# A change to a kernel

A Trainium2 kernel in raw Bass. Each change is traced through the code before it is run; then its result is given, and at the end why.

## The inputs

From the reference program:

~~~python
kernel_name = 'mk_adj_ffn_d2_adj_r2_b4b8c9'
~~~

The reference program's inputs, by name, type and shape:

~~~text
x: float32 [4096, 256]
adj: float32 [4096, 4096]
L0_gnn_W: float32 [256, 256]
L0_gnn_b: float32 [256]
L0_ffn_Wg: float32 [256, 8]
L0_ffn_bg: float32 [8]
L0_ffn_W1: float32 [8, 256, 1024]
L0_ffn_b1: float32 [8, 1024]
L0_ffn_W2: float32 [8, 1024, 256]
L0_ffn_b2: float32 [8, 256]
L1_gnn_W: float32 [256, 256]
L1_gnn_b: float32 [256]
~~~

## The kernel

This version passes the check below. Parts that the changes do not touch are left out, as marked.

~~~python
import concourse.bass as bass
from concourse import mybir
P = 128
T = 4096
NT = T // P
D = 256
DC = D // P
F = 1024
FC = F // P
E = 8
G = 8
NG = NT // G
# ... lines 13 to 27 left out
WS = 64.0
# ... lines 29 to 39 left out
W2_UNIT0 = E * DC
# ... lines 41 to 44 left out
ROW = D + E
# ... lines 46 to 52 left out
    def __init__(self, eng, sem, base=0):
        self.eng, self.sem, self.base, self.n = eng, sem, base, 0
# ... lines 55 to 59 left out
    def link(self, ins):
        self.did(ins)
        self.wait()
def program(nc, x, adjT, W0, b0, Wg, bg, W1, b1t, W2, b2, WL, bL, identity, upper, out):
    ln_rows = nc.dram_tensor("ln_rows", [T + P, ROW], F32, kind="Internal").ap()
# ... lines 65 to 84 left out
    before = keep("before", [P, P], F32)
    ones = keep("ones", [P, P], F32)
    before16 = keep("before16", [P, P], F16)
    ones16 = keep("ones16", [P, P], F16)
    zeros16 = keep("zeros16", [P, P], F16)
# ... lines 90 to 93 left out
    xg = keep("xg", [P, NT, E], F32)
# ... lines 95 to 132 left out
    root_warm = keep("root_warm", [P, 1], F32)
# ... lines 134 to 140 left out
    agg = work("agg", [P, NT, D], F32)
    AFTER_AGG = work.at
    HALF_UNIT = 512
    w1_flat = experts[:, 0:W2_UNIT0, :, :].rearrange("p u h (k f) -> p (u h k) f", f=HALF_UNIT)
# ... lines 145 to 151 left out
    pb = [nc.alloc_psum_tensor(f"bank{i}", [P, 512], F32) for i in range(8)]
    sems = {}
    def sem(name):
        if name not in sems:
            sems[name] = nc.alloc_semaphore(name)
        return sems[name]
# ... lines 158 to 161 left out
    def norm_root(a, tag, turn):
        a.wait_ge(sem(tag + "var_ready"), turn + 1)
        a.activation(std[:, :], mv[:, :, 1], ACT.Sqrt, bias=eps_col[:, 0:1]).then_inc(sem(tag + "std_ready"), 1)
# ... lines 165 to 171 left out
    def keep_busy(pe, bank, n):
        for _ in range(n):
# ... lines 174 to 176 left out
    w = Region(W_AT + W2_UNIT0 * 4096, X_AT)
# ... lines 178 to 191 left out
    mv0 = w("mv0", [P, NT, 2], F32)
    norm0 = [w(f"norm0{i}", [P, NT], F32) for i in range(5)]
    SHARED_AT = w.at
    unit_f = [w(f"unit_f{i}", [P, 1024], F32) for i in range(2)]
    w_f = w("w_f", [P, 2, DC, D], F32)
    w0_end = w("w0_end", [P, D], F32)
    wg_sb = w("wg_sb", [P, DC, E], F32)
    wg_end = w("wg_end", [P, E], F32)
    wgx = w("wgx", [P, DC, E], F32)
# ... lines 201 to 208 stand in the diff
    xn8 = w("xn8", [P, G, D], F32)
    w = Region(SUM_AT, SUMS_END)
    row_hot = [w(f"row_hot{i}", [P, HOTS, P], F16) for i in range(2)]
    blk_hot = [w(f"blk_hot{i}", [P, HOTS, BLOCKS], F16) for i in range(2)]
    chosen16 = [w(f"chosen16{k}", [P, NT, E], F16) for k in range(2)]
    mix = w("mix", [P, NT, E], F32)
    running = w("running", [P, NT + 1, E], F32)
    best = [w(f"best{k}", [P, NT], F32) for k in range(2)]
    nearest = w("nearest", [P, NT], F32)
# ... lines 218 to 242 left out
    weights = [(ident[:, :], identity),
               (w_f[:, 0, :, :], W0.rearrange("(c p) n -> p c n", p=P)),
               (w_f[:, 1, :, :], WL.rearrange("(c p) n -> p c n", p=P)),
# ... lines 246 to 252 left out
    x_v = x.rearrange("(n p) d -> p n d", p=P)
# ... lines 254 to 258 left out
    LAST = D - 1
    BIG = 3.0e38
    UNIT_AT = {}
    for s, at in ((0, range(12, 30, 12)), (1, range(4, 30, 4)), (2, range(4, 30, 4))):
        for j in at:
            UNIT_AT[s, j] = len(UNIT_AT)
    assert len(UNIT_AT) == W2_UNIT0 and NS == 4 and RING == G
    def unit_out(u, h):
        return w1_v[:, u, h, :, :]
    def unit_in(t):
        return unit_f[t][:, :].rearrange("p (h f) -> p h f", h=2)
    def middle_stage(u):
        return stage[(u - W2_UNIT0) % MIDDLE_RING]
# ... lines 272 to 275 left out
    def over_tiles(ap):
        return ap.unsqueeze(1).broadcast_to([P, NT, E])
    def over_experts(ap):
        return ap.unsqueeze(2).broadcast_to([P, NT, E])
    AHEAD = 4
    w = Region(WORK_AT, LATE_AT)
    rows = w("rows", [P, SR, ROW], F32)
    rows_end = w.at
    warm_row = Region(WORK_AT + 8192, LATE_AT)("warm_row", [P, D], F32)
    first_tokens = keep("first_tokens", [P, AHEAD * SR], I32)
    def gather(pool, indices, at):
        for r in range(SR):
# ... lines 288 to 314 stand in the diff
            def store_x1(g):
                sp.wait_ge(sem("x1_ready"), (g + 1) * G)
                sp.dma_start(x_rows[g * G * P:(g + 1) * G * P, :].rearrange("(n p) d -> p n d", p=P), agg[:, g * G:(g + 1) * G, :]
                             ).then_inc(sem("x1_stored"), 16)
            def store_rows(g):
                sp.wait_ge(sem("rows_lo_ready"), (g + 1) * G)
                k = g * G - NT // 2
                sp.dma_start(ln_rows[g * G * P:(g + 1) * G * P, 0:D].rearrange("(n p) d -> p n d", p=P), rows_late[:, k:k + G, :].bitcast(F32)
                             ).then_inc(sem("late_stored"), 16)
            def load_middle_unit(u):
                k = u - W2_UNIT0
                if k >= MIDDLE_RING:
                    sp.wait_ge(sem("middle_lo"), k - MIDDLE_RING + 1)
                sp.dma_start(middle_stage(u)[:, :].rearrange("p (f d) -> p f d", d=D), W2_u[k]
                             ).then_inc(sem(f"middle_loaded{k % MIDDLE_RING}"), 16)
            for k in range(4):
                sp.wait_ge(sem("adj_used"), 3 * NT + 29 + k + RING)
                sp.wait_ge(sem("deg_ready"), 3 * NT + 29 + k + RING)
                load_middle_unit(W2_UNIT0 + k)
            for g in range(2):
                store_x1(g)
            for k in range(4, 6):
                load_middle_unit(W2_UNIT0 + k)
            store_x1(2)
            for k in range(6, 8):
                load_middle_unit(W2_UNIT0 + k)
            store_rows(2)
            store_x1(3)
            for k in range(8, 10):
                load_middle_unit(W2_UNIT0 + k)
            store_rows(3)
            for k in range(2):
                sp.wait_ge(sem(f"early_stored{k}"), 16 * (NT // 8))
            for k in range(UNITS - LATE_UNIT0):
                sp.dma_start(late_stage[k][:, :].rearrange("p (f d) -> p f d", d=D), W2_u[LATE_UNIT0 - W2_UNIT0 + k]
                             ).then_inc(sem("late_loaded"), 16)
            for u in range(W2_UNIT0 + 10, LATE_UNIT0):
                load_middle_unit(u)
            sp.wait_ge(sem("mix_ready"), 1)
            sp.dma_start(ln_rows[0:T, D:ROW].rearrange("(n p) d -> p n d", p=P), mix[:, :, :]
                         ).then_inc(sem("mix_stored"), 16)
            sp.wait_ge(sem("x1_stored"), 16 * NG)
            sp.wait_ge(sem("late_stored"), 16 * 2)
# ... lines 358 to 367 stand in the diff
            pool.iota(val_i[:, 0:NT // 2], [[P, NT // 2]], base=-T // 2, channel_multiplier=1).then_inc(sem("numbers_set"), 1)
            pool.iota(val_i[:, NT // 2:NT], [[P, NT // 2]], base=1, channel_multiplier=1).then_inc(sem("numbers_set"), 1)
            pool.iota(count_i[:, :], [[1, P]], base=0, channel_multiplier=0).then_inc(sem("numbers_set"), 1)
            pool.iota(step16_i[:, :], [[1, 16]], base=0, channel_multiplier=0).then_inc(sem("numbers_set"), 1)
            pool.iota(spare_i[:, :], [[1, 1]], base=T // 2, channel_multiplier=1).then_inc(sem("numbers_set"), 1)
            pool.iota(slots_i[:, :], [[SLOT, 2 * MAX_PAIRS]], base=0, channel_multiplier=0).then_inc(sem("numbers_set"), 1)
            def split_row(n):
# ... lines 375 to 380 stand in the diff
            pool.wait_ge(sem("weights_loaded"), 16 * len(weights))
            pool.wait_ge(sem("ones_set"), 6)
            pool.tensor_copy(w0s[:, 0, DC - 1, D:D + 1], ident[:, LAST % P:LAST % P + 1]).then_inc(sem("pick_set"), 1)
# ... lines 384 to 390 stand in the diff
                k = 2 * m % G
                pool.dma_start(x_ring[:, k:k + 2, :], x_v[:, 2 * m:2 * m + 2, :]).then_inc(sem(f"x_again{m % (G // 2)}"), 16)
            def low_row(n):
                pool.wait_ge(sem("rows_hi_ready"), n + 1)
                pool.tensor_tensor(place(n)[:, D:2 * D], xn8[:, n % G, :], place(n)[:, 0:D], ALU.subtract
                                   ).then_inc(sem("rows_lo_ready"), 1)
            def store_pair(n):
                pool.wait_ge(sem("rows_lo_ready"), n + 2)
# ... lines 399 to 407 stand in the diff
                low_row(n)
                if n % 2:
                    store_pair(n - 1)
                    load_x_again(G + n // 2)
            def split_middle(u):
                pool.wait_ge(sem("middle_hi"), 2 * (u - W2_UNIT0) + 2)
                pool.tensor_tensor(experts[:, u, 1, :], middle_stage(u)[:, :], experts[:, u, 0, :], ALU.subtract
                                   ).then_inc(sem("middle_lo"), 1)
            for k in range(4):
                split_middle(W2_UNIT0 + k)
            for n in range(2 * G, 3 * G):
                low_row(n)
            for k in range(4, 6):
                split_middle(W2_UNIT0 + k)
            for n in range(3 * G, NT):
                low_row(n)
            for u in range(W2_UNIT0 + 6, LATE_UNIT0):
# ... lines 425 to 428 left out
            pool.wait_ge(sem("x1_stored"), 16 * NG)
            pool.indirect_dma_start(warm_row[:, :], None, x[:, :], bass.IndirectOffsetOnAxis(ap=spare_i[:, 0:1], axis=0)
                                    ).then_inc(sem("warmed"), 16)
            pool.wait_ge(sem("mix_stored"), 16)
            pool.wait_ge(sem("tokens_ready"), 1)
            pool.tensor_copy(first_tokens[:, :], tokens[:, 0:AHEAD * SR]).then_inc(sem("token_ready"), 1)
            pool.wait_ge(sem("token_ready"), 1)
            gather(pool, first_tokens, 0)
# ... lines 437 to 443 stand in the diff
            def row_factors(g):
                at, tiles = PIECES[g]
                part = slice(at, at + tiles)
                v.wait_ge(sem(f"x_loaded{g}"), 16)
                st.wait()
                st.did(v.memset(carry[:, 0:1], 0.0))
                for n in range(at, at + tiles):
                    st.did(v.bn_stats(stats0[:, n, :], agg[:, n, :]))
# ... lines 452 to 455 left out
                v.tensor_scalar(var[:, part], mv0[:, part, 1], EPS, None, ALU.add).then_inc(sem("n0_var_ready"), 1)
                v.wait_ge(sem("n0_std_ready"), g + 1)
                st.link(v.reciprocal(r[:, part], root[:, part]))
                st.link(v.tensor_tensor(t1[:, part], r[:, part], r[:, part], ALU.mult))
                st.link(v.tensor_tensor(t2[:, part], t1[:, part], var[:, part], ALU.mult))
                st.link(v.tensor_scalar(t1[:, part], t2[:, part], -0.5, 1.5, ALU.mult, ALU.add))
                st.link(v.tensor_tensor(t2[:, part], t1[:, part], r[:, part], ALU.mult))
                st.link(v.tensor_copy(r[:, part], t2[:, part]))
            def rows(g):
                at, tiles = PIECES[g]
                for n in range(at, at + tiles):
                    if n >= XN_RING:
# ... lines 468 to 477 stand in the diff
                    v.wait_ge(sem("sum_hi_ready"), s * 4 + k + 1)
                    v.scalar_tensor_tensor(out=sum_lo[:, c, ib * HALF_SWEEP:(ib + 1) * HALF_SWEEP], in0=mine(s)[k][:, :],
                                           scalar=SUM_SCALE, in1=sum_hi[:, c, ib * HALF_SWEEP:(ib + 1) * HALF_SWEEP],
                                           op0=ALU.mult, op1=ALU.subtract).then_inc(sem("sum_lo_ready"), 1)
            def take_rows(n):
                bank = other(n // OT + 1)[n % OT % 4]
                v.wait_ge(sem("agg_ps_ready"), n + 1)
                v.tensor_copy(tail[:, n, :], bank[:, D:W0C])
                v.tensor_copy(agg[:, n, :], bank[:, 0:D]).then_inc(sem("agg_taken"), 1)
            def centre_weights():
                v.wait_ge(sem("weights_loaded"), 16 * len(weights))
                v.tensor_tensor(w_f[:, 0, :, :], w_f[:, 0, :, :], w0_end[:, :].unsqueeze(1).broadcast_to([P, DC, D]), ALU.subtract
                                ).then_inc(sem("w0_centred"), 1)
                v.tensor_copy(ident16[:, :], ident[:, :]).then_inc(sem("ident16_ready"), 1)
                v.tensor_tensor(wgx[:, :, :], wg_sb[:, :, :], wg_end[:, :].unsqueeze(1).broadcast_to([P, DC, E]), ALU.subtract
                                ).then_inc(sem("wgx_ready"), 1)
                v.wait_ge(sem("wgx_ready"), 1)
                v.tensor_scalar(wgx16[:, :, 0, :], wgx[:, :, :], WS, None, ALU.mult).then_inc(sem("wgx_ready"), 1)
                v.wait_ge(sem("wgx_ready"), 2)
                v.scalar_tensor_tensor(out=wgx16[:, :, 1, :], in0=wgx[:, :, :], scalar=WS, in1=wgx16[:, :, 0, :],
                                       op0=ALU.mult, op1=ALU.subtract).then_inc(sem("wgx_ready"), 1)
                v.wait_ge(sem("wg_sum_ready"), 1)
                v.scalar_tensor_tensor(out=wgc[:, :, :], in0=pb[7][:, 0:E].unsqueeze(1).broadcast_to([P, DC, E]), scalar=-1.0 / D,
                                       in1=wg_sb[:, :, :], op0=ALU.mult, op1=ALU.add).then_inc(sem("wgc_ready"), 1)
            def split_w0():
                for k, ws in enumerate((w0s, wLs)):
                    v.wait_ge(sem("w_hi_ready"), k + 1)
                    v.scalar_tensor_tensor(out=ws[:, 1, :, 0:D], in0=w_f[:, k, :, :], scalar=WS, in1=ws[:, 0, :, 0:D],
                                           op0=ALU.mult, op1=ALU.subtract).then_inc(sem("w_lo_ready"), 1)
            def take_w0T():
                v.wait_ge(sem("w0T_ps_ready"), 1)
                v.tensor_copy(w0T[:, :, :].rearrange("p c n -> p (c n)"), pb[7][:, :]).then_inc(sem("w0T_ready"), 1)
            def split_w0g():
                v.wait_ge(sem("w0g_ps_ready"), 1)
                w0g = pb[7][:, 0:DC * E].rearrange("p (c e) -> p c e", c=DC)
                v.tensor_scalar(w0s[:, 0, :, D + 2:W0C], w0g, WS, None, ALU.mult).then_inc(sem("w0g_ready"), 1)
                v.wait_ge(sem("w0g_ready"), 1)
                v.scalar_tensor_tensor(out=w0s[:, 1, :, D + 2:W0C], in0=w0g, scalar=WS, in1=w0s[:, 0, :, D + 2:W0C],
                                       op0=ALU.mult, op1=ALU.subtract).then_inc(sem("w0g_ready"), 1)
            def take_transposed(n):
                v.wait_ge(sem("xT_ps_ready"), n + 1)
                if n >= 2:
                    v.wait_ge(sem("xT_used"), n - 1)
                v.tensor_copy(xT[n % 2][:, :, :, :].rearrange("p h c n -> p (h c n)"), pb[4 + n % 2][:, 0:D].bitcast(F16)
# ... lines 522 to 533 stand in the diff
                for dst, src in ((val, val_i), (count16, count_i), (spare, spare_i), (before16, before)):
                    v.tensor_copy(dst[:, :], src[:, :]).then_inc(sem("numbers_taken"), 1)
                for e in range(E):
                    v.memset(rev[:, e:e + 1], float(E - e)).then_inc(sem("numbers_taken"), 1)
                    v.memset(own_at[:, e:e + 1], float(P * e)).then_inc(sem("numbers_taken"), 1)
            for g in range(len(PIECES)):
                row_factors(g)
# ... lines 541 to 566 stand in the diff
                v.wait_ge(sem("deg_ready"), RING + 3 * NT + at + tiles)
                st.link(v.tensor_reduce(dg[:, part], degp[:, :, part].rearrange("p s j -> p j s"), AX, ALU.add))
                st.link(v.tensor_scalar(dg[:, part], dg[:, part], WS * FLAG * SUM_SCALE, None, ALU.mult))
                st.link(v.reciprocal(rdeg[:, part], dg[:, part]))
            def x_pair(n):
                if n % 2 == 0:
                    m = n // 2
                    v.wait_ge(sem(f"x_again{m % (G // 2)}"), m // (G // 2) * 16 + 16)
            def add_mean(n):
                x_pair(n)
                v.scalar_tensor_tensor(out=agg[:, n, :], in0=agg[:, n, :], scalar=rdeg[:, n:n + 1], in1=x_ring[:, n % G, :],
                                       op0=ALU.mult, op1=ALU.add).then_inc(sem("x1_ready"), 1)
            def add_late_mean(n, bank):
# ... lines 580 to 583 left out
                v.scalar_tensor_tensor(out=agg[:, n, :], in0=bank[:, 0:D], scalar=rdeg[:, n:n + 1], in1=x_ring[:, n % G, :],
                                       op0=ALU.mult, op1=ALU.add).then_inc(sem("x1_ready"), 1)
            def row_stats(n):
# ... lines 587 to 589 left out
                st.did(v.bn_stats(stats[:, n % G, :], agg[:, n, :]))
            def row_roots(g, meanwhile=None):
                part = slice(g * G, (g + 1) * G)
                st.wait()
                st.did(v.memset(carry[:, 1:2], 0.0))
                for b in range(G):
                    st.did(v.bn_aggr(mv[:, b, :], stats[:, b, :]))
                st.wait()
                v.tensor_scalar(ve[:, :], mv[:, :, 1], EPS, None, ALU.add).then_inc(sem("n1_var_ready"), 1)
                if meanwhile is not None:
                    meanwhile()
                v.wait_ge(sem("n1_std_ready"), g + 1)
                st.link(v.reciprocal(rstd[:, :], std[:, :]))
                st.link(v.tensor_tensor(nt1[:, :], rstd[:, :], rstd[:, :], ALU.mult))
                st.link(v.tensor_tensor(nt2[:, :], nt1[:, :], ve[:, :], ALU.mult))
                st.link(v.tensor_scalar(nt1[:, :], nt2[:, :], -0.5, 1.5, ALU.mult, ALU.add))
                st.link(v.tensor_tensor(r1[:, part], nt1[:, :], rstd[:, :], ALU.mult))
                if g:
                    v.scalar_tensor_tensor(out=shift1[:, part], in0=mv[:, :, 0], scalar=-1.0, in1=r1[:, part],
                                           op0=ALU.mult, op1=ALU.mult).then_inc(sem("shift_ready"), 1)
            def normalise(n):
                v.tensor_scalar(xn8[:, n % G, :], agg[:, n, :], mv[:, n % G, 0:1], r1[:, n:n + 1], ALU.subtract, ALU.mult
# ... lines 612 to 618 left out
            row_roots(0)
# ... lines 620 to 626 left out
            row_roots(1)
# ... lines 628 to 634 left out
            row_roots(2)
# ... lines 636 to 642 left out
            row_roots(3)
            st = Steps(v, sem("v_route"))
            v.wait_ge(sem("numbers_taken"), 4 + 2 * E)
            v.wait_ge(sem("xg_taken"), 1)
            v.wait_ge(sem("gates_copied"), 1)
            st.link(v.tensor_tensor(logit, logit, over_experts(rdeg[:, :]), ALU.mult))
            st.link(v.tensor_tensor(logit, logit, xg[:, :, :], ALU.add))
            st.link(v.tensor_tensor(logit, logit, over_experts(r1[:, :]), ALU.mult))
            st.link(v.tensor_tensor(logit, logit, over_tiles(bg_all[:, :]), ALU.add))
            def pick(scores, best, one_hot):
                st.link(v.tensor_reduce(best, scores, AX, ALU.max))
                st.link(v.tensor_tensor(key, scores, over_experts(best), ALU.is_equal))
# ... lines 655 to 657 left out
                v.tensor_tensor(one_hot, key, over_experts(nearest[:, :]), ALU.is_equal).then_inc(sem("choice_ready"), 1)
# ... lines 659 to 664 left out
            v.tensor_tensor(gap[:, :], gap_top, best[0][:, :], ALU.subtract).then_inc(sem("gap_ready"), 1)
# ... lines 666 to 679 left out
            st.link(v.scalar_tensor_tensor(out=base[:, :], in0=end_at[:, :], scalar=float(-P), in1=need, op0=ALU.add, op1=ALU.subtract))
            st.link(v.tensor_tensor(own_lead[:, :], own_at[:, :], base[:, :], ALU.subtract))
# ... lines 682 to 701 left out
            def over_pairs(numbers):
                return numbers.unsqueeze(1).broadcast_to([P, HOTS, numbers.shape[1]])
            def over_columns(values, n, columns):
                return values[:, n:n + HOTS].unsqueeze(2).broadcast_to([P, HOTS, columns])
            BATCHES = 2 * NT // HOTS
            for q in range(BATCHES):
# ... lines 708 to 714 left out
                if q == BATCHES // 2:
# ... lines 716 to 719 left out
                    st.did(v.tensor_tensor(mix[:, :, :], chosen16[0][:, :, :], over_experts(share[1]), ALU.mult))
                    st.link(v.tensor_tensor(score, chosen16[1][:, :, :], over_experts(share[2]), ALU.mult))
# ... lines 722 to 730 left out
            st.did(v.tensor_scalar(tokens[:, BLOCKS:BLOCKS + 4 * SR], spare[:, 0:1].broadcast_to([P, 4 * SR]), float(T // 2), None, ALU.add))
            st.wait()
            v.sem_inc(sem("tokens_ready"), 1)
            st.link(v.tensor_copy(slots_f, slots_i[:, :]))
            st.link(v.tensor_tensor(past, slots_f.unsqueeze(2).broadcast_to([P, 2 * MAX_PAIRS, E]),
                                    end_at[:, :].unsqueeze(1).broadcast_to([P, 2 * MAX_PAIRS, E]), ALU.is_ge))
            st.link(v.tensor_reduce(slots_f, past, AX, ALU.add))
            st.did(v.tensor_scalar(table[:, 0:2 * MAX_PAIRS], slots_f, float(E - 1), None, ALU.min))
            st.link(v.tensor_scalar(table[:, LAST_SLOT:LAST_SLOT + 1], end_at[:, E - 1:E], -1.0, None, ALU.add))
            st.link(v.tensor_single_scalar(table[:, LAST_SLOT:LAST_SLOT + 1], table[:, LAST_SLOT:LAST_SLOT + 1],
# ... lines 741 to 749 stand in the diff
                a.wait_ge(sem("n0_var_ready"), g + 1)
                a.activation(norm0[4][:, part], norm0[0][:, part], ACT.Sqrt).then_inc(sem("n0_std_ready"), 1)
            def high_row(n):
                a.wait_ge(sem("xn_ready"), n + 1)
                a.copy(feat0[:, n, 0, 0:LAST], xn_ring[:, n % XN_RING, 0:LAST]).then_inc(sem("hid_hi_ready"), 1)
            def add_degree(s, j):
                a.wait_ge(sem(f"adj_full{j % RING}"), (s * (NT // RING) + j // RING) * 16 + 16)
                a.wait_ge(sem("deg_ready"), s * NT + j + RING)
                a.activation(spent[:, :], adj_f[j % RING][:, :], ACT.Copy, accum_out=degp[:, s, j:j + 1]
                             ).then_inc(sem("deg_ready"), 1)
                if (s, j) in UNIT_AT:
                    u = UNIT_AT[s, j]
                    a.wait_ge(sem(f"unit_loaded{u % 2}"), u // 2 * 16 + 16)
                    a.mul(unit_out(u, 0), unit_in(u % 2), WS).then_inc(sem("unit_hi"), 1)
# ... lines 764 to 771 left out
            def late_root(g):
                a.wait_ge(sem("n1_var_ready"), g + 1)
                a.activation(std[:, :], ve[:, :], ACT.Sqrt).then_inc(sem("n1_std_ready"), 1)
            def normalise(n):
                a.wait_ge(sem("shift_ready"), n // G)
                a.wait_ge(sem("rows_lo_ready"), n - G + 1)
                a.activation(xn8[:, n % G, :], agg[:, n, :], ACT.Identity, bias=shift1[:, n:n + 1], scale=r1[:, n:n + 1]
                             ).then_inc(sem("xn8_ready"), 1)
            def high_late_row(n):
                a.wait_ge(sem("xn8_ready"), n + 1)
                if 4 <= n < NT // 2:
                    a.wait_ge(sem(f"early_stored{n // 2 % 2}"), n // 4 * 16)
                if n == NT // 2:
                    a.wait_ge(sem("adj_used"), 3 * NT + 28 + RING)
                a.copy(place(n)[:, 0:D], xn8[:, n % G, :]).then_inc(sem("rows_hi_ready"), 1)
            def take_tail(n):
                a.wait_ge(sem("x1_ready"), n + 1)
# ... lines 789 to 797 stand in the diff
                next_high_rows(min(NT, 4 + j * 4 // 3), min(NT, 4 + (j + 1) * 4 // 3))
                add_degree(0, j)
                if j == 23:
                    a.wait_ge(sem("b0_loaded"), 16)
                    for k, ws in enumerate((w0s, wLs)):
                        a.mul(ws[:, 0, :, 0:D], w_f[:, k, :, :], WS).then_inc(sem("w_hi_ready"), 1)
            for s in (1, 2):
                high_sums(s - 1)
                for j in range(NT):
                    add_degree(s, j)
            high_sums(2)
            for j in range(NT):
                add_degree(3, j)
                if j in (13, 21, 30):
                    late_root((13, 21, 30).index(j))
# ... lines 813 to 818 left out
            def high_middle(u):
                k = u - W2_UNIT0
# ... lines 821 to 823 left out
                a.mul(experts[:, u, 0, :], middle_stage(u)[:, :], WS).then_inc(sem("middle_hi"), 1)
                a.mul(middle_stage(u)[:, :], middle_stage(u)[:, :], WS).then_inc(sem("middle_hi"), 1)
            for k in range(2):
                high_middle(W2_UNIT0 + k)
# ... lines 828 to 832 left out
            for k in range(2, 4):
                high_middle(W2_UNIT0 + k)
# ... lines 835 to 837 left out
            for k in range(4, 6):
                high_middle(W2_UNIT0 + k)
# ... lines 840 to 842 left out
            for k in range(6, 8):
                high_middle(W2_UNIT0 + k)
            a.wait_ge(sem("gap_ready"), 1)
            a.activation(gap_exp[:, :], gap[:, :], ACT.Exp).then_inc(sem("exp_ready"), 1)
            for u in range(W2_UNIT0 + 8, LATE_UNIT0):
                high_middle(u)
            a.wait_ge(sem("middle_lo"), LATE_UNIT0 - W2_UNIT0)
            a.wait_ge(sem("late_loaded"), 16 * (UNITS - LATE_UNIT0))
            for k in range(UNITS - LATE_UNIT0):
                a.mul(experts[:, LATE_UNIT0 + k, 0, :], late_stage[k][:, :], WS).then_inc(sem("late_hi"), 1)
        @block.tensor
        def _(pe):
            pe.sem_inc(sem("adj_used"), RING)
# ... lines 856 to 868 left out
            def rows_out(n, bank):
                k = n % OT
                project(pe, bank[:, 0:W0C], sum_hi, sum_lo, slice(k * P, (k + 1) * P), w0s, W0C).then_inc(sem("agg_ps_ready"), 1)
# ... lines 872 to 880 left out
            def gate_row(n):
# ... lines 882 to 889 left out
                last.then_inc(sem("xT_used"), 1)
            def weight_work(j):
                if j == 10:
                    pe.wait_ge(sem("weights_loaded"), 16 * len(weights))
                    for c in range(DC):
                        last = pe.matmul(pb[7][:, 0:E], ones[:, :], wg_sb[:, c, :], start=(c == 0), stop=(c == DC - 1))
                    last.then_inc(sem("wg_sum_ready"), 1)
                if j == 21:
                    pe.wait_ge(sem("b0_loaded"), 16)
                    pe.wait_ge(sem("wgc_ready"), 1)
                    for kc in range(DC):
# ... lines 901 to 913 stand in the diff
                if j == XT_FROM:
                    pe.wait_ge(sem("ident16_ready"), 1)
# ... lines 916 to 930 stand in the diff
                at = ROWS_OUT_LAST if s == NS - 1 else ROWS_OUT_AT
                for j in range(NT):
                    tile_sums(s, j)
                    if at <= j < at + OT:
                        n = (s - 1) * OT + j - at
                        if j == at:
                            pe.wait_ge(sem("w_lo_ready"), 2)
                            pe.wait_ge(sem("pick_set"), 1)
# ... lines 939 to 954 left out
            pe.matmul(pb[1][:, 0:NT * E], ones16[:, :], chosen[0], start=True, stop=False)
            pe.wait_ge(sem("choice_ready"), 2)
            pe.matmul(pb[0][:, 0:NT * E], before16[:, :], chosen[1], start=False, stop=True)
            pe.matmul(pb[1][:, 0:NT * E], ones16[:, :], chosen[1], start=False, stop=True).then_inc(sem("ranks_ready"), 1)
# ... lines 959 to 966 left out
    w.at = rows_end
# ... lines 968 to 979 left out
    with nc.Block(no_gpsimd_drain=True) as block:
        @block.sync
        def _(sp):
            sp.dma_start(b2_all[:, :, :].rearrange("p e n -> p (e n)"), b2.rearrange("(a e) n -> a (e n)", a=1).partition_broadcast(P)
                         ).then_inc(sem("b2_loaded"), 16)
            sp.wait_ge(sem("w2_parts"), UNITS - W2_UNIT0)
            for j in range(EARLY):
                sp.dma_start(adj_early[j][:, :], adj_v[j, :, 0:SWEEP]).then_inc(sem(f"adj_g_full{j}"), 16)
        @block.gpsimd
        def _(pool):
            pool.sem_inc(sem("y_free"), SR)
# ... lines 991 to 993 left out
            def landed_until(s, r):
                pool.wait_ge(sem("landed"), (s * SR + r) * 16 + 16)
                pool.sem_inc(sem("waited"), 1)
            def rows_free(s):
                pool.wait_ge(sem("rT_ps_ready"), s + 1)
                pool.wait_ge(sem("gates_taken"), s + 1)
                pool.sem_inc(sem("waited"), 1)
# ... lines 1001 to 1003 left out
            def scaled(s, r):
                pool.wait_ge(sem("y_scaled"), (s + 1) * SR + r + 1)
                pool.sem_inc(sem("waited"), 1)
# ... lines 1007 to 1013 left out
            with pool.Fori(0, last) as s:
# ... lines 1015 to 1019 left out
                pool.sem_inc(sem("y_free"), 1)
# ... lines 1021 to 1024 left out
                pool.sem_inc(sem("y_free"), 1)
# ... lines 1026 to 1030 left out
            pool.sem_inc(sem("slots_done"), 1)
        @block.tensor
        def _(pe):
# ... lines 1034 to 1047 left out
            def first_layer(s, e, q):
                pe.wait_ge(sem("act_f_ready"), s * FQ + q + 1)
                for k in range(2):
                    f = 2 * q + k
                    for mine_e, at, width in shares_of(e):
                        m = 0
                        for c in range(DC):
                            for wh, xh in ((0, 0), (0, 1), (1, 0)):
                                last = pe.matmul(pb[2 + q][:, k * SLOT + at:k * SLOT + at + width],
                                                 w1_part(mine_e * DC + (f // FQ * W2_UNIT0 + c), wh)[:, (f % FQ) * P:(f % FQ + 1) * P],
# ... lines 1058 to 1060 left out
            def second_layer(s, e, q):
                pe.wait_ge(sem("act_h_ready"), s * FQ + q + 1 + FQ)
                for k in range(2):
                    f = 2 * q + k
                    for ah, wh in ((0, 0), (0, 1), (1, 0)):
                        for r in range(SR):
                            last = pe.matmul(pb[6 + r][:, 0:D], act_h[:, ah, f, r * P:(r + 1) * P],
                                             experts[:, ds(e[r] * DC + (W2_UNIT0 + f // UH), 1), wh,
# ... lines 1069 to 1074 left out
            pe.sem_inc(sem("act_h_used"), FQ)
# ... lines 1076 to 1099 left out
            pe.sem_inc(sem("rT_ps_ready"), 1)
# ... lines 1101 to 1106 left out
        def _(a):
            a.sem_inc(sem("act_f_ready"), FQ)
            a.wait_ge(sem("cnt_ready"), 1)
            a.activation(root[:, :], root_in[:, :], ACT.Sqrt).then_inc(sem("cnt_root"), 1)
            a.activation(warm[:, :], std[:, :], ACT.Gelu)
            last_slot = a.value_load(table[0:1, LAST_SLOT:LAST_SLOT + 1], min_val=2 * T // SLOT - 1, max_val=MAX_SLOTS - 1)
            def gelus(s, e):
                for q in range(FQ):
                    a.wait_ge(sem("act_ps_ready"), s * FQ + q + 1)
                    a.wait_ge(sem("act_h_ready"), s * FQ + q + 1)
                    for k in range(2):
                        for mine_e, at, width in shares_of(e):
                            last = a.activation(act_f[q][:, k, at:at + width], pb[2 + q][:, k * SLOT + at:k * SLOT + at + width], ACT.Gelu,
                                                bias=b1_sb[:, ds(mine_e * FC + (2 * q + k), 1)], scale=1.0 / WS)
# ... lines 1121 to 1125 left out
            a.activation(root_warm[:, :], std[:, 0:1], ACT.Sqrt)
        @block.vector
        def _(v):
            v.sem_inc(sem("act_h_ready"), FQ)
            v.sem_inc(sem("y_taken"), 1)
            v.sem_inc(sem("y_scaled"), SR)
# ... lines 1132 to 1135 left out
            def split_hidden(s, q):
# ... lines 1137 to 1141 left out
                v.tensor_tensor(act_h[:, 1, 2 * q:2 * q + 2, :], act_f[q][:, :, :], hi, ALU.subtract
# ... lines 1143 to 1153 left out
            def split_late(k):
                v.wait_ge(sem("late_hi"), k + 1)
                v.scalar_tensor_tensor(out=experts[:, LATE_UNIT0 + k, 1, :], in0=late_stage[k][:, :], scalar=WS,
                                       in1=experts[:, LATE_UNIT0 + k, 0, :], op0=ALU.mult, op1=ALU.subtract
                                       ).then_inc(sem("w2_parts"), 1)
            def take_y(s):
# ... lines 1160 to 1162 left out
                for r in range(SR):
                    last = v.scalar_tensor_tensor(out=y_f[:, r, :], in0=pb[6 + r][:, 0:D], scalar=1.0 / WS,
# ... lines 1165 to 1178 left out
            def count_roots():
# ... lines 1180 to 1187 left out
                st.did(v.tensor_scalar(dinv_y[:, :], dinv[:, :], 1.0 / (YS * FLAG * SUM2_SCALE * WS), None, ALU.mult))
# ... lines 1189 to 1193 left out
            v.sem_inc(sem("w2_parts"), LATE_UNIT0 - W2_UNIT0)
# ... lines 1195 to 1219 left out
            v.sem_inc(sem("gates_taken"), 1)
# ... lines 1221 to 1257 left out
    assert sum(tiles for _, tiles in GROUPS) == NT
# ... lines 1259 to 1272 left out
    with nc.Block(no_gpsimd_drain=True) as block:
        @block.sync
        def _(sp):
            def load_x2(g):
                at, tiles = PIECES[g]
                sp.dma_start(x_sb[:, at:at + tiles, :], x2_v[:, at:at + tiles, :]).then_inc(sem(f"x_loaded{g}"), 16)
            def load_tile(s, j):
                at, tiles = GROUPS[s]
                sp.wait_ge(sem("adj_g_used"), s * NT + j + 1)
                sp.dma_start(adj_g[slot_of(s, j)][:, 0:tiles * P], adj_v[j, :, at * P:(at + tiles) * P]
                             ).then_inc(sem(f"adj_g_full{slot_of(s, j)}"), 16)
            load_x2(0)
            for g in range(1, len(PIECES)):
# ... lines 1286 to 1293 left out
            sp.wait_ge(sem("out_made"), at + tiles)
            for lo, hi in ((0, OUTPUT_LO), (OUTPUT_LO + 32, D), (OUTPUT_LO, OUTPUT_LO + 32)):
                if lo == OUTPUT_LO:
                    sp.wait_ge(sem("out_ready"), LAST_GROUP + 1)
                sp.dma_start(out_v[:, at:at + tiles, lo:hi], made[LAST_GROUP % 2][:, 0:tiles, lo:hi]).then_inc(sem("last_stored"), 16)
            sp.wait_ge(sem("last_stored"), 48)
        @block.gpsimd
        def _(pool):
# ... lines 1302 to 1312 left out
            pool.sem_inc(sem("feat_ready"), 2)
            for n in range(NT):
# ... lines 1315 to 1317 left out
                pool.tensor_tensor(feat[:, n, 1, :], scaled[:, n % 2, :], feat[:, n, 0, :], ALU.subtract
# ... lines 1319 to 1327 left out
        def _(v):
            v.sem_inc(sem("proj_ready"), 4)
            v.sem_inc(sem("x3_ready"), 2)
            def factors(st, tiles, tag, turn):
                part = slice(0, tiles)
# ... lines 1333 to 1348 left out
            def low_sums(s):
                for k in range(halves(s) * DC):
                    ib, c = k // DC, k % DC
                    v.wait_ge(sem("agg_hi_ready"), sums_before(s) + k + 1)
                    v.scalar_tensor_tensor(out=agg_lo[:, c, ib * HALF_SWEEP:(ib + 1) * HALF_SWEEP], in0=mine(s)[k][:, :],
                                           scalar=SUM2_SCALE, in1=agg_hi[:, c, ib * HALF_SWEEP:(ib + 1) * HALF_SWEEP],
                                           op0=ALU.mult, op1=ALU.subtract).then_inc(sem("agg_lo_ready"), 1)
# ... lines 1356 to 1364 left out
            def finish_rows(s, st):
                n, tiles = GROUPS[s]
                part = slice(0, tiles)
                factors(st, tiles, "n3_", s)
                for b in range(tiles):
                    st.did(v.tensor_scalar(z[:, b, :], x_sb[:, n + b, 0:LOOKED], mv[:, b, 0:1], rstd[:, b:b + 1],
                                           ALU.subtract, ALU.mult))
# ... lines 1372 to 1378 left out
                st.did(v.scalar_tensor_tensor(out=hot_s, in0=z[:, part, ALU_LO:ALU_LO + 48], scalar=0.5,
                                              in1=rank[:, :].unsqueeze(1).broadcast_to([P, tiles, 48]),
# ... lines 1381 to 1398 left out
                st.link(v.tensor_tensor(steps[:, part, :], step16[:, :].unsqueeze(1).broadcast_to([P, tiles, 16]),
                                        off[:, part].unsqueeze(2).broadcast_to([P, tiles, 16]), ALU.add))
# ... lines 1401 to 1405 left out
                st.link(v.tensor_tensor(add32[:, part, :, :], steps[:, part, :].unsqueeze(2).broadcast_to([P, tiles, 2, 16]),
                                        nib_i[:, part, :].unsqueeze(3).broadcast_to([P, tiles, 2, 16]), ALU.is_equal))
# ... lines 1408 to 1412 left out
            for g, (at, tiles) in enumerate(PIECES):
                v.wait_ge(sem(f"x_loaded{g}"), 32)
# ... lines 1415 to 1421 left out
                for k in range(tiles):
                    v.wait_ge(sem("feat_ready"), at + k + 1)
                    v.tensor_scalar(scaled[:, (at + k) % 2, :], x_sb[:, at + k, :], mv[:, k, 0:1], scale[:, k:k + 1],
                                    ALU.subtract, ALU.mult).then_inc(sem("scaled_ready"), 1)
            st = Steps(v, sem("v_norm3"))
            for s, (n, tiles) in enumerate(GROUPS):
# ... lines 1428 to 1438 left out
        def _(a):
# ... lines 1440 to 1455 left out
            for g, (at, tiles) in enumerate(PIECES):
# ... lines 1457 to 1465 left out
        def _(pe):
            pe.sem_inc(sem("adj_g_used"), RING2)
# ... lines 1468 to 1483 left out
            def rows_out(s, k):
                project(pe, bank_of(s, k)[:, 0:D], agg_hi, agg_lo, slice(k * P, (k + 1) * P), wLs, D).then_inc(sem("proj_ps_ready"), 1)
# ... lines 1486 to 1501 left out
def kernel(x, adj, L0_gnn_W, L0_gnn_b, L0_ffn_Wg, L0_ffn_bg, L0_ffn_W1, L0_ffn_b1, L0_ffn_W2, L0_ffn_b2, L1_gnn_W, L1_gnn_b):
# ... lines 1503 to 1505 left out
    arrays = {
        "x": np.asarray(x),
        "adjT": np.asarray(adj).T,
        "W0": np.asarray(L0_gnn_W), "b0": np.asarray(L0_gnn_b),
# ... lines 1510 to 1524 left out
~~~

## The check

Each version is built for the chip and then run in the instruction-level simulator with its race detector on. The run must end, and the outputs must be finite and agree with the reference within bounds. A version can fail by a data race, a semaphore race, a deadlock, NaN or inf, wrong values, a read of memory that it has not written, or a refusal by the build. The simulator fills memory that was never written with NaN and refuses most reads of bytes that still belong to an earlier tile.

## Change 1, to the kernel above

~~~diff
--- before.py
+++ after.py
@@ -201,8 +201,8 @@
     wgx16 = w("wgx16", [P, DC, 2, E], F16)
     wgc = w("wgc", [P, DC, E], F32)
     w0T = w("w0T", [P, DC, D], F32)
+    zrow = w("zrow", [P, ROW], F32)
     xT = [w(f"xT{i}", [P, 2, DC, P], F16) for i in range(2)]
-    zrow = w("zrow", [P, ROW], F32)
     w = Region(SHARED_AT, W_AT)
     x_ring = w("x_ring", [P, G, D], F32)
     rows_early = w("rows_early", [P, 4, 2 * D], F16)
@@ -288,27 +288,35 @@
             pool.indirect_dma_start(rows[:, r, :], None, ln_rows[:, :],
                                     bass.IndirectOffsetOnAxis(ap=indices[:, at + r:at + r + 1], axis=0)
                                     ).then_inc(sem("rows_loaded"), 16)
-    XT_FROM, XT_EACH, ROWS_OUT_AT, ROWS_OUT_LAST = 20, 3, 4, 20
-    PIECES = ((0, 2), (2, 6), (8, 8), (16, 8), (24, 8))
+    XT_FROM, XT_EACH, XT_TILES, ROWS_OUT_AT, ROWS_OUT_LAST = 20, 3, NT, 4, 20
+    PIECES = ((0, 4), (4, 4), (8, 8), (16, 8), (24, 8))
+    X_AFTER = {0: 1, 3: 2, 7: 3, 12: 4}
+    ROOT_BEFORE = {0: 0, 4: 1, 8: 2, 13: 3, 21: 4}
     with nc.Block(no_gpsimd_drain=True) as block:
         @block.sync
         def _(sp):
             def load_unit(u):
                 sp.wait_ge(sem("unit_lo"), u + 1)
                 sp.dma_start(unit_f[u % 2][:, :], W1_unit[u]).then_inc(sem(f"unit_loaded{u % 2}"), 16)
+            def load_x(g):
+                at, tiles = PIECES[g]
+                sp.dma_start(agg[:, at:at + tiles, :], x_v[:, at:at + tiles, :]).then_inc(sem(f"x_loaded{g}"), 16)
+            load_x(0)
             for s in range(NS):
                 for j in range(NT):
                     sp.wait_ge(sem("adj_used"), s * NT + j + 1)
                     sp.wait_ge(sem("deg_ready"), s * NT + j + 1)
                     sp.dma_start(adj_f[j % RING][:, :], adj_v[j, :, s * SWEEP:(s + 1) * SWEEP]).then_inc(sem(f"adj_full{j % RING}"), 16)
-                    if (s, j) == (0, 3):
+                    if s == 0 and j in X_AFTER:
+                        load_x(X_AFTER[j])
+                    if (s, j) == (0, 6):
                         for dst, src in weights:
                             sp.dma_start(dst, src).then_inc(sem("weights_loaded"), 16)
+                    if (s, j) == (0, 22):
+                        sp.wait_ge(sem("w0_centred"), 1)
+                        sp.dma_start(w_f[LAST % P:LAST % P + 1, 0, DC - 1, :], b0.rearrange("(a n) -> a n", a=1)).then_inc(sem("b0_loaded"), 16)
                     if (s, j) in UNIT_AT:
                         load_unit(UNIT_AT[s, j])
-                    if (s, j) == (0, 24):
-                        sp.wait_ge(sem("w0_centred"), 1)
-                        sp.dma_start(w_f[LAST % P:LAST % P + 1, 0, DC - 1, :], b0.rearrange("(a n) -> a n", a=1)).then_inc(sem("b0_loaded"), 16)
                 if s == 0:
                     for dst, src in consts:
                         sp.dma_start(dst, src).then_inc(sem("consts_loaded"), 16)
@@ -358,10 +366,10 @@
             sp.wait_ge(sem("mix_stored"), 16)
         @block.gpsimd
         def _(pool):
+            pool.memset(ones16[:, :], 1.0).then_inc(sem("ones_set"), 1)
+            pool.memset(zeros16[:, :], 0.0).then_inc(sem("ones_set"), 1)
             pool.memset(feat0[:, :, 0, LAST:D], 1.0).then_inc(sem("ones_set"), 1)
             pool.memset(feat0[:, :, 1, LAST:D], 0.0).then_inc(sem("ones_set"), 1)
-            pool.memset(ones16[:, :], 1.0).then_inc(sem("ones_set"), 1)
-            pool.memset(zeros16[:, :], 0.0).then_inc(sem("ones_set"), 1)
             pool.memset(w0s[:, :, :, D:D + 2], 0.0).then_inc(sem("ones_set"), 1)
             pool.memset(zrow[:, :], 0.0).then_inc(sem("zrow_set"), 1)
             pool.memset(ones[:, :], 1.0).then_inc(sem("ones_set"), 1)
@@ -375,6 +383,7 @@
                 pool.wait_ge(sem("hid_hi_ready"), n + 1)
                 pool.tensor_tensor(feat0[:, n, 1, 0:LAST], xn_ring[:, n % XN_RING, 0:LAST], feat0[:, n, 0, 0:LAST], ALU.subtract
                                    ).then_inc(sem("hid_lo_ready"), 1)
+            pool.sem_inc(sem("unit_lo"), 2)
             pool.sem_inc(sem("hid_lo_ready"), 2)
             for n in range(NT):
                 split_row(n)
@@ -384,7 +393,17 @@
             pool.wait_ge(sem("zrow_set"), 1)
             pool.dma_start(ln_rows[T:, :], zrow[:, :]).then_inc(sem("spare_zeroed"), 16)
             pool.dma_start(x_rows[T:, :], zrow[:, 0:D]).then_inc(sem("spare_zeroed"), 16)
+            def split_unit(u):
+                pool.wait_ge(sem("unit_hi"), u + 1)
+                pool.tensor_scalar(unit_f[u % 2][:, :], unit_f[u % 2][:, :], WS, None, ALU.mult).then_inc(sem("unit_scaled"), 1)
+                pool.wait_ge(sem("unit_scaled"), u + 1)
+                pool.tensor_tensor(unit_out(u, 1), unit_in(u % 2), unit_out(u, 0), ALU.subtract).then_inc(sem("unit_lo"), 1)
+            for u in range(W2_UNIT0):
+                split_unit(u)
             pool.wait_ge(sem("spare_zeroed"), 32)
+            pool.wait_ge(sem("w_lo_ready"), 2)
+            pool.wait_ge(sem("w0g_ready"), 2)
+            pool.wait_ge(sem("xT_used"), XT_TILES)
             def load_x_again(m):
                 if m >= G // 2:
                     pool.wait_ge(sem("x1_ready"), 2 * m + 2 - G)
@@ -399,9 +418,6 @@
                 pool.dma_start(ln_rows[n * P:(n + 2) * P, 0:D].rearrange("(n p) d -> p n d", p=P), rows_early[:, n % 4:n % 4 + 2, :].bitcast(F32)
                                ).then_inc(sem(f"early_stored{n // 2 % 2}"), 16)
             pool.wait_ge(sem("unit_lo"), W2_UNIT0 + 2)
-            pool.wait_ge(sem("xT_used"), NT)
-            pool.wait_ge(sem("w_lo_ready"), 2)
-            pool.wait_ge(sem("w0g_ready"), 2)
             for m in range(G):
                 load_x_again(m)
             for n in range(2 * G):
@@ -437,7 +453,6 @@
             pool.wait_ge(sem("warmed"), 16)
         @block.vector
         def _(v):
-            v.sem_inc(sem("unit_lo"), 2)
             v.sem_inc(sem("agg_taken"), 4)
             st = Steps(v, sem("v_norm0"))
             var, r, t1, t2, root = norm0
@@ -468,10 +483,6 @@
                         v.wait_ge(sem("hid_lo_ready"), n + 1 + 2 - XN_RING)
                     v.tensor_scalar(xn_ring[:, n % XN_RING, :], agg[:, n, :], mv0[:, n, 0:1], r[:, n:n + 1], ALU.subtract, ALU.mult
                                     ).then_inc(sem("xn_ready"), 1)
-            def split_unit(u):
-                v.wait_ge(sem("unit_hi"), u + 1)
-                v.scalar_tensor_tensor(out=unit_out(u, 1), in0=unit_in(u % 2), scalar=WS, in1=unit_out(u, 0),
-                                       op0=ALU.mult, op1=ALU.subtract).then_inc(sem("unit_lo"), 1)
             def low_sums(s):
                 for k in range(4):
                     ib, c = k // DC, k % DC
@@ -522,12 +533,15 @@
                               ).then_inc(sem("xT_ready"), 1)
             def take_x_gates():
                 st = Steps(v, sem("v_xg"))
-                v.wait_ge(sem("xT_used"), NT)
-                sums = pb[6][:, :].rearrange("p (n h e) -> p n h e", n=NT, h=2)
-                st.link(v.tensor_copy(xg[:, :, :], sums[:, :, 0, :]))
-                st.link(v.tensor_tensor(xg[:, :, :], sums[:, :, 1, :], xg[:, :, :], ALU.add))
-                st.link(v.scalar_tensor_tensor(out=t1[:, :], in0=var[:, :], scalar=1.0 / WS, in1=r[:, :], op0=ALU.mult, op1=ALU.mult))
-                v.tensor_tensor(xg[:, :, :], xg[:, :, :], over_experts(t1[:, :]), ALU.mult).then_inc(sem("xg_taken"), 1)
+                tiles = slice(0, XT_TILES)
+                v.wait_ge(sem("xT_used"), XT_TILES)
+                sums = pb[6][:, 0:XT_TILES * 2 * E].rearrange("p (n h e) -> p n h e", n=XT_TILES, h=2)
+                st.link(v.tensor_copy(xg[:, tiles, :], sums[:, :, 0, :]))
+                v.tensor_tensor(xg[:, tiles, :], sums[:, :, 1, :], xg[:, tiles, :], ALU.add).then_inc(sem("xg_read"), 1)
+                st.link(v.scalar_tensor_tensor(out=t1[:, tiles], in0=var[:, tiles], scalar=1.0 / WS, in1=r[:, tiles], op0=ALU.mult, op1=ALU.mult))
+                v.wait_ge(sem("xg_read"), 1)
+                v.tensor_tensor(xg[:, tiles, :], xg[:, tiles, :], t1[:, tiles].unsqueeze(2).broadcast_to([P, XT_TILES, E]), ALU.mult
+                                ).then_inc(sem("xg_taken"), 1)
             def take_numbers():
                 v.wait_ge(sem("numbers_set"), 6)
                 v.wait_ge(sem("consts_loaded"), 16 * len(consts))
@@ -541,26 +555,19 @@
                 rows(g)
                 if g == 3:
                     centre_weights()
-            for n in range(NT):
+            take_w0T()
+            split_w0()
+            for n in range(XT_TILES):
                 take_transposed(n)
-                if n == 10:
-                    take_w0T()
-                    split_w0()
-                if n in (14, 24):
-                    split_unit((14, 24).index(n))
-            split_w0g()
+                if n == 18:
+                    split_w0g()
             take_x_gates()
-            take_numbers()
             for s in (1, 2):
                 low_sums(s - 1)
-                u = UNIT_AT[s, 4]
-                split_unit(u)
+                if s == 1:
+                    take_numbers()
                 for k in range(OT):
                     take_rows((s - 1) * OT + k)
-                    if k % 2:
-                        split_unit(u + 1 + k // 2)
-                for k in (5, 6):
-                    split_unit(u + k)
             st = Steps(v, sem("v_norm1"))
             def degrees(at, tiles):
                 part = slice(at, at + tiles)
@@ -741,9 +748,9 @@
                                            SLOT.bit_length() - 1, ALU.arith_shift_right))
         @block.scalar
         def _(a):
-            for g, (at, tiles) in enumerate(PIECES):
-                a.dma_start(agg[:, at:at + tiles, :], x_v[:, at:at + tiles, :]).then_inc(sem(f"x_loaded{g}"), 16)
             a.sem_inc(sem("deg_ready"), RING)
+            a.wait_ge(sem("ones_set"), 1)
+            a.activation(root_warm[:, :], ones16[:, 0:1], ACT.Sqrt)
             def row_roots(g):
                 at, tiles = PIECES[g]
                 part = slice(at, at + tiles)
@@ -789,9 +796,8 @@
                 a.copy(tail[:, n, :], late[n - 3 * G][:, D:W0C]).then_inc(sem("tail_taken"), 1)
             def next_high_rows(n, until):
                 for n in range(n, until):
-                    starts = [at for at, tiles in PIECES]
-                    if n in starts:
-                        row_roots(starts.index(n))
+                    if n in ROOT_BEFORE:
+                        row_roots(ROOT_BEFORE[n])
                     high_row(n)
             next_high_rows(0, 4)
             for j in range(NT):
@@ -901,13 +907,16 @@
                         for c in range(DC):
                             last = pe.transpose(pb[7][:, kc * D + c * P:kc * D + (c + 1) * P], w_f[:, 0, c, kc * P:(kc + 1) * P], ident[:, :])
                     last.then_inc(sem("w0T_ps_ready"), 1)
-                if j == 30:
+                if j == 26:
                     pe.wait_ge(sem("w0T_ready"), 1)
                     for c in range(DC):
                         for kc in range(DC):
                             last = pe.matmul(pb[7][:, c * E:(c + 1) * E], w0T[:, kc, c * P:(c + 1) * P], wgc[:, kc, :],
                                              start=(kc == 0), stop=(kc == DC - 1))
                     last.then_inc(sem("w0g_ps_ready"), 1)
+            pe.wait_ge(sem("ones_set"), 2)
+            for _ in range(90):
+                pe.matmul(pb[7][:, 0:P], ones16[:, :], zeros16[:, :], start=True, stop=True)
             pe.wait_ge(sem("ones_set"), 6)
             pe.wait_ge(sem("hid_hi_ready"), 1)
             for j in range(NT):
@@ -916,15 +925,15 @@
                     pe.wait_ge(sem("wgx_ready"), 3)
                 def row_gates(k):
                     n = (j - XT_FROM) * XT_EACH + k
-                    if n < NT:
+                    if k < XT_EACH and n < XT_TILES:
                         transpose_row(n)
-                    if 0 < n <= NT:
+                    if k < XT_EACH and 0 < n <= XT_TILES:
                         gate_row(n - 1)
                 tile_sums(0, j, row_gates if j >= XT_FROM else None)
                 weight_work(j)
             for s in range(1, NS):
                 if s == 1:
-                    pe.wait_ge(sem("xg_taken"), 1)
+                    pe.wait_ge(sem("xg_read"), 1)
                     pe.wait_ge(sem("w0g_ready"), 2)
                 else:
                     pe.wait_ge(sem("agg_taken"), (s - 1) * OT + 4)
~~~

### Trace

1. The hunks in order.
   - Region: `zrow` moves ahead of `xT`, so `xT[0..1]` shift by the room that `zrow` takes; the total is unchanged.
   - Constants: new XT_TILES = NT = 32, PIECES = (0,4),(4,4),(8,8),(16,8),(24,8), X_AFTER, ROOT_BEFORE.
   - Sync: x pieces load from `sp` into `agg` (`x_loaded{g}`); weights after tile 6; b0 after (0,22).
   - Pool: `ones16` and `zeros16` memsets come first (`ones_set`); the `unit_lo` base and `split_unit` move to Pool, with new `unit_scaled`; three waits move earlier.
   - Vector: `split_unit` is removed; `take_x_gates` gains `xg_read`; `take_w0T` and `split_w0` go before the `take_transposed` loop; `split_w0g` at n == 18; `take_numbers` moves into s == 1.
   - Scalar: no x loads; a `root_warm` Sqrt reading `ones16`; roots by ROOT_BEFORE.
   - Tensor: the w0g matmuls move from j == 30 to j == 26; 90 warm matmuls into `pb[7]`; `k < XT_EACH` guards; the wait before sweep 1 becomes `xg_read`.

2. Region. `zrow` is [P, 264] F32 = 1056 bytes, so `xT` keeps 4-byte alignment. Pool writes `zrow` by memset and the DMA waits `zrow_set`. Pool waits `spare_zeroed` 32 before `load_x_again` overwrites the shared bytes. `xT_used` 32 is also waited before it. The swap closes.

3. x loads. Do the pieces arrive before they are needed, given that `sp` blocks on `adj_used` and `deg_ready`? Tile 7 needs both at 8, which the RING base supplies (RING == G == 8), so pieces 0 to 3 issue freely. Tile 12 needs 13, that is, five tiles finished. In scalar iteration j, rows 4+j*4//3 up to 4+(j+1)*4//3 are made: j = 3 makes row 8 (root 2), j = 7 makes row 13 (root 3), j = 13 makes row 21 (root 4). Degree 4 follows rows up to 9, which need pieces 0 to 2 only. So piece 4 issues well before row 21. No cycle here.

4. Roots earlier than the piece start. Scalar stops before row 13 for `n0_var_ready` 4, while vector must first finish `rows(2)` up to n = 15, which waits `hid_lo_ready` 15+1+2-XN_RING. With rows 0 to 12 split, the count is 2+13 = 15, so XN_RING of at least 3 is needed. Root 4 before row 21 gives 26-XN_RING against 23, the same condition. XN_RING stands in left-out lines, so this stays undecided.

5. Pool `split_unit`. Scalar's `a.mul(unit_out(u,0), unit_in(...))` increments `unit_hi` on completion; Pool waits u+1, scales `unit_f` in place, waits `unit_scaled` u+1, then subtracts. The reload waits `unit_lo` u+1; with base 2, unit 2 needs 3, that is, unit 0 split. The operands are SBUF only, which Pool may read. Units use WS once: scaled f32 minus f16 high part, as before. It closes.

6. Warm-ups. Scalar waits `ones_set` 1 and PE waits 2; the first two Pool memsets are now `ones16` and `zeros16`, in that order, on one engine. The 90 matmuls write `pb[7]`, and PE's later writes there use start=True at j == 10 or are transposes. Vector's first reads of `pb[7]` wait `wg_sum_ready` and later counts. This closes.

7. `take_x_gates`. The second `tensor_tensor` increments `xg_read`; the multiply waits it and `t1` is linked. Its PSUM input count is one per instruction. PE's release at `xg_read` follows the last read of `pb[6]` there. It closes.

8. The vector order against PE. After the pieces, vector runs:
   `take_w0T()` / `split_w0()` / `for n in range(XT_TILES): take_transposed(n)`.
   `take_w0T` begins with `v.wait_ge(sem("w0T_ps_ready"), 1)`. That increment is made in `weight_work` under `if j == 21:`, on the last transpose of `w_f`. In the PE loop `tile_sums(0, j, row_gates if j >= XT_FROM else None)` stands before `weight_work(j)`, and XT_FROM stays 20. Does PE reach `weight_work(21)` without help from `take_transposed`?

9. Run j = 20 on PE. `row_gates(0)`: n = 0, `transpose_row(0)`. `row_gates(1)`: n = 1, `transpose_row(1)`, then `0 < 1 <= 32` holds and `gate_row(0)` is issued. k must run through 0, 1 and 2, since otherwise rows would be skipped among the 12*3 = 36 slots. `gate_row(0)` ends with `last.then_inc(sem("xT_used"), 1)` and is the consumer of `xT[0]`, which only `take_transposed(0)` fills, signalled by `xT_ready`. The opening wait of `gate_row` is in left-out lines, but `take_transposed` raises `xT_ready` for exactly this hand-over, and without a wait the passing kernel would race on `xT`.

10. So PE stands at `gate_row(0)` in j = 20, waiting `xT_ready` 1. Vector stands at `take_w0T`, waiting `w0T_ps_ready` 1, which comes only at the end of j = 21. PE's queue holds the j = 21 work behind the blocked matmul; the Trainium skill's TensorE page says MATMULs keep program order and only weight loads are pulled ahead, so the transposes cannot overtake. The old code called `take_w0T` after n == 10, whose transpose is in j = 23, after `weight_work(21)`; that is why it had no cycle.

11. Could a different engine break the cycle? `xT_ready` has one printed producer, vector's `take_transposed`. `w0T_ps_ready` has one, PE. The b0 load at (0,22) needs `adj_used` 23 = 15 tiles finished, and `w0_centred` from `centre_weights()` at g == 3, which vector has passed. So b0 arrives, yet nothing releases either engine.

12. Remaining place: `split_w0g` at n == 18 waits `w0g_ps_ready` from j == 26. Row 18 is transposed in j = 26 at k = 0, and row 19's transpose and `gate_row(18)` need only `xT_ready` 19, already given. Before `weight_work(26)`, PE needs `gate_row(19)` at k = 2 (n = 20), which needs `take_transposed(19)`, queued on vector behind `split_w0g`. That is a second cycle of the same kind: vector after n = 18 waits for the end of j = 26, while PE in j = 26 waits for `xT_ready` 20.

13. Weighing. The cycle of steps 8 to 10 is met on every schedule, at j = 20, before the cycle of step 12. The XN_RING question is only possible. No race or unwritten read was found in the printed lines before that point. The forecast is that PE and vector wait on each other for ever.

Verdict before the run: it deadlocks (chance of passing: 5 in 100).

### Result

The version deadlocked.

~~~text
DeadlockException: Deadlock detected!
simulate(): machine quiescent with 34 timeline(s) still parked — deadlock:
  core 0 I-1196: parked on SemWait { wait: SyncWait { sync_type: semaphore, id: 167, ant_name: Some("w0T_ps_ready"), wait_mode: sem_ge_imm, wait_value: Some(1), wait_reg: None }, receive_overhead_ns: 7 }
  core 0 I-2123: parked on SemWait { wait: SyncWait { sync_type: semaphore, id: 109, ant_name: Some("adj_full4"), wait_mode: sem_ge_imm, wait_value: Some(64), wait_reg: None }, receive_overhead_ns: 4 }
  core 0 I-279: parked on SemWait { wait: SyncWait { sync_type: semaphore, id: 101, ant_name: Some("adj_used"), wait_mode: sem_ge_imm, wait_value: Some(29), wait_reg: None }, receive_overhead_ns: 0 }
  core 0 I-3011: parked on SemWait { wait: SyncWait { sync_type: semaphore, id: 171, ant_name: Some("xT_ready"), wait_mode: sem_ge_imm, wait_value: Some(1), wait_reg: None }, receive_overhead_ns: 29 }
[cut]
~~~

## Trying a fix

Steps 8 to 10 found this: vector is parked on `w0T_ps_ready` 1 (I-1196), while I-3011 waits for `xT_ready` 1, likely in `gate_row(0)`. Step 12's second cycle, at `split_w0g`, must be mended too: both calls belong after the rows that PE needs first.

~~~diff
--- before.py
+++ after.py
@@ -556,9 +556,10 @@
                 if g == 3:
                     centre_weights()
-            take_w0T()
-            split_w0()
             for n in range(XT_TILES):
                 take_transposed(n)
-                if n == 18:
+                if n == 10:
+                    take_w0T()
+                    split_w0()
+                if n == 20:
                     split_w0g()
             take_x_gates()
~~~

PE needs `xT_ready` 5 before `weight_work(21)` and 20 before `weight_work(26)`; vector now gives 11 and 21 before it waits for their results. Row 10 is transposed in j = 23, so `w0T_ready` still comes before j = 26 needs it. Scalar's wait for `adj_full4` 64 means j = 28, so `w_hi_ready` is already given. The remaining risk is a fault that the deadlock hid, in the Pool splits or the later region reuse. Chance of passing: 86 in 100.

The patched version passed the check.

The run bears out the cause: with the three calls moved, no wait is left in a ring and the outputs agree. It is a cure, though the patched version was not run on a chip. It gives up the early place of `take_w0T` and `split_w0`, which return to n == 10. By the gate counts, n == 4 for them and n == 19 for `split_w0g` would already do. No run tested either move alone.

## Why change 1 failed

The deciding rule is in the code: a wait on vector must not precede the `take_transposed` on which PE depends to reach the increment that the wait needs. Before the change, `take_w0T` stood after n == 10 and `split_w0g` after the whole loop, so vector had already filled what the gates ahead of each increment consume.

A chip would hang too: the Trainium skill's page on debugging hangs lists unsatisfiable semaphore waits as a cause.

The trace in hindsight. Steps 8 to 10 decided it. One detail proves false: step 7 says that the second `tensor_tensor` increments `xg_read`, but it is the first, the add, and the second is the multiply; the conclusion of that step is not affected. Step 6 leaves out a later write to `pb[7]`: the w0g matmuls at j == 26 are neither at j == 10 nor transposes. They start with `start=(kc == 0)`, so its conclusion stands too. Step 9 rests on left-out lines for the opening wait of `gate_row`; the parked `xT_ready` 1 very likely is that wait. Step 4 left XN_RING open, with at least 3 needed; the failing run settles that doubt, since the parked `adj_full4` wait at 64 belongs to tile 28, after scalar passed rows 13 and 21. The second cycle, of step 12, was never reached in the failing version; the patched version does not have it, as `split_w0g` stands at n == 20.

To carry over. When a change moves a consumer's wait ahead of a loop on an in-order engine, or ahead of some of its trips, find the producer's increment and count which trips of that loop the producing engine needs before it can issue it.
